# A change to a kernel

A Trainium2 kernel in raw Bass. Each change is traced through the code before it is run; then its result is given, and at the end why.

## The inputs

From the reference program:

~~~python
kernel_name = 'mk_early_fusion_d2_tok_img1024_r4_685913'
~~~

The reference program's inputs, by name, type and shape:

~~~text
x: float32 [16, 3, 96, 96]
txt: float32 [16, 128, 256]
L0_tok_cls_token: float32 [1, 1, 256]
L0_tok_cls_pos_embedding: float32 [1, 1, 256]
L0_tok_ln1_g: float32 [768]
L0_tok_ln1_b: float32 [768]
L0_tok_W: float32 [768, 256]
L0_tok_bias: float32 [256]
L0_tok_ln2_g: float32 [256]
L0_tok_ln2_b: float32 [256]
L0_attn_W_in: float32 [256, 560]
L0_attn_b_in: float32 [560]
L0_attn_A_log: float32 [16]
L0_attn_W_out: float32 [256, 256]
L0_attn_b_out: float32 [256]
L0_ffn_macro_w: float32 [256, 4]
L0_ffn_micro_w: float32 [4, 256, 2]
L0_ffn_gate_w: float32 [8, 256, 512]
L0_ffn_up_w: float32 [8, 256, 512]
L0_ffn_down_w: float32 [8, 512, 256]
L1_attn_Wq: float32 [256, 256]
L1_attn_bq: float32 [256]
L1_attn_Wk: float32 [256, 256]
L1_attn_bk: float32 [256]
L1_attn_Wv: float32 [256, 256]
L1_attn_bv: float32 [256]
L1_attn_Wf: float32 [256, 256]
L1_attn_bf: float32 [256]
L1_ffn_w1: float32 [4, 256, 1024]
L1_ffn_b1: float32 [4, 1024]
L1_ffn_w2: float32 [4, 1024, 256]
L1_ffn_b2: float32 [4, 256]
L1_ffn_wr: float32 [256, 4]
L1_ffn_br: float32 [4]
~~~

## The kernel

This version passes the check below. Parts that the changes do not touch are left out, as marked.

~~~python
from contextlib import ExitStack
import numpy as np
import concourse.bass as bass
from concourse import mybir
F32 = mybir.dt.float32
BF16 = mybir.dt.bfloat16
F16 = mybir.dt.float16
I32 = mybir.dt.int32
U32 = mybir.dt.uint32
ALU = mybir.AluOpType
ACT = mybir.ActivationFunctionType
AX = mybir.AxisListType.X
AXS = [mybir.AxisListType.X, mybir.AxisListType.XY]
P = 128
BATCH, TEXT, D = 16, 128, 256
GRID, PATCH, CH = 6, 16, 3
IMG = GRID * GRID + 1
SEQ = IMG + TEXT
# ... lines 19 to 21 left out
PER = 3
# ... lines 23 to 71 left out
GRAM, ROOT = 256, 64.0
# ... lines 73 to 96 left out
    def link(self, ins):
        ins.then_inc(self.sem, 1)
        if self.loop is None:
            self.n += 1
            self.eng.wait_ge(self.sem, self.n)
        else:
            self.loop[1] += 1
            self.eng.wait_ge(self.sem, self.loop[0] * self.loop[2] + (self.n + self.loop[1]))
# ... lines 105 to 125 left out
def batch_cols(view, t, rows):
# ... lines 127 to 129 left out
    part = view[:, :, bass.ds((t - BATCH) * (PER * SEQ), PER * SEQ)]
    return part.rearrange("p k (b s) -> p k b s", s=SEQ)[:, :, 0:nb, 0:IMG]
# ... lines 132 to 135 left out
def build(nc, txt, patches, wtok, cols, rows_a, consts, pe_table, wsmall, w0, wattn, rows_f, w1, wsmall1,
          b2rows, out):
    with ExitStack() as ctx:
# ... lines 139 to 180 left out
        PS = ctx.enter_context(nc.psum_tensor("PS", [P, 8, 512], F32))
# ... lines 182 to 187 left out
        k_ident = cst[:, 0:P]
# ... lines 189 to 338 left out
        dve_done = sem("dve_done")
# ... lines 340 to 371 left out
        count_psum = sem("count_psum")
# ... lines 373 to 476 left out
        def keep_clock(n, bank):
            for _ in range(n):
                nc.tensor.matmul(PS[:, bank, 0:P], onesb[:, :], onesb[:, :], start=True, stop=True)
        def pe_count(pe, done):
            pe.wait_ge(choice_ready, done + 1)
            flat = ohb.rearrange("p g t -> p (g t)")
            nc.tensor.matmul(PS[:, 7, 0:4 * NT], upper[:, :], flat, start=True, stop=True)
            nc.tensor.matmul(PS[:, 7, 128:128 + 4 * NT], onesb[:, :], flat, start=True, stop=True)\
                .then_inc(count_psum, 1)
# ... lines 486 to 577 left out
            chain.link(nc.vector.tensor_tensor_scan(flat(upto), k_reset, counted(P), 0.0, ALU.mult, ALU.add))
            n_of = upto[:, :, NT - 1:NT].broadcast_to([P, 4, NFULL])
            full = raf[:, 0:4 * NFULL].rearrange("p (g k) -> p g k", g=4)
            chain.link(nc.vector.tensor_tensor(full, n_of, k_fill[:, :, :], ALU.is_gt))
            tl, st = sm[:, 0:4], sm[:, 4:8]
            over_tokens = lambda ap: ap.unsqueeze(2).broadcast_to([P, 4, NT])
            chain.link(nc.vector.tensor_reduce(tl, full[:, :, 1:NFULL:2], AX, ALU.add))
            chain.link(nc.vector.tensor_reduce(odd, full[:, :, 0:NFULL:2], AX, ALU.add))
            chain.link(nc.vector.tensor_tensor_scan(st[:, 1:4], onesf[:, 0:3], tl[:, 0:3], 0.0, ALU.mult, ALU.add))
            chain.link(nc.vector.tensor_tensor(odd, odd, tl, ALU.subtract))
            chain.link(nc.vector.tensor_scalar(sm[:, 8:16], sm[:, 0:8], float(T1), None, ALU.mult))
            chain.link(nc.vector.tensor_tensor_scan(so[:, 1:4], onesf[:, 0:3], odd[:, 0:3], 0.0, ALU.mult, ALU.add))
            chain.link(nc.vector.tensor_tensor(moved, sl, paired, ALU.add))
            chain.link(nc.vector.scalar_tensor_tensor(out=moved, in0=so, scalar=-float(P), in1=moved, op0=ALU.mult,
                                                      op1=ALU.subtract))
            chain.link(nc.vector.tensor_tensor(upto, upto, of_tile, ALU.subtract))
            chain.link(nc.vector.tensor_tensor(before_, in_tile, upto, ALU.add))
            chain.link(nc.vector.tensor_tensor(upto, before_, over_tokens(paired), ALU.is_ge))
            last = 2 * pairs + singles - 1
            chain.link(nc.vector.scalar_tensor_tensor(out=upto, in0=over_tokens(moved), scalar=float(P * last), in1=upto,
                                                      op0=ALU.add, op1=ALU.mult))
            chain.link(nc.vector.tensor_tensor(before_, before_, over_tokens(sl), ALU.add))
            chain.link(nc.vector.tensor_tensor(before_, before_, upto, ALU.add))
            for c in range(choices):
                chain.link(nc.vector.tensor_tensor(total, oh[:, c], before_, ALU.mult))
                sum_over(chain, posf[:, c, :], total)
            slots_of = posf[:, 0:choices, :]
            row_of, first_of = low7[:, 0:choices, :], high7[:, 0:choices, :]
            chain.link(nc.vector.tensor_tensor(pos[:, 0:choices, :], slots_of,
                                               k_far.unsqueeze(1).broadcast_to([P, choices, NT]), ALU.add))
            chain.link(nc.vector.tensor_scalar(row_of, pos[:, 0:choices, :], P - 1, None, ALU.bitwise_and))
            nc.vector.tensor_scalar(minus[:, 0:choices, :], row_of, -1.0, None, ALU.mult).then_inc(rows_known, 1)
            chain.link(nc.vector.tensor_scalar(first_of, pos[:, 0:choices, :], -P, None, ALU.bitwise_and))
            n = choices * NT
            each = lambda ap, m: ap.rearrange("p c t -> p (c t)").unsqueeze(2).broadcast_to([P, n, m])
            along = lambda ap, m: ap.unsqueeze(1).broadcast_to([P, n, m])
            chain.link(nc.vector.tensor_tensor(intile[:, :, 2, :], each(first_of, tiles), along(slot_at[:, 0:tiles], tiles),
                                               ALU.is_equal))
            nc.vector.tensor_tensor(intile[:, :, 0, :], intile[:, :, 2, :],
                                    k_tile[:, 0:n].unsqueeze(2).broadcast_to([P, n, tiles]), ALU.mult)
            nc.vector.tensor_scalar(intile[:, :, 1, :], intile[:, :, 2, :], k_row, None, ALU.mult)
            for c0, c1 in row_pieces(done):
                nc.vector.tensor_tensor(inrow[:, c0:c1, :], each(row_of, P)[:, c0:c1],
                                        along(k_iota, P)[:, c0:c1], ALU.is_equal).then_inc(hot_ready, 1)
            sf, sg_ = tok[:, 0, 0:tiles], tok[:, 1, 0:singles]
            chain.link(nc.vector.tensor_scalar(st, st, 2.0, None, ALU.mult))
            chain.link(nc.vector.tensor_scalar(sf, k_slot[:, 0:tiles], st[:, 1:2], None, ALU.is_ge))
            for g in (2, 3):
                chain.link(nc.vector.scalar_tensor_tensor(out=sf, in0=k_slot[:, 0:tiles], scalar=st[:, g:g + 1],
                                                          in1=sf, op0=ALU.is_ge, op1=ALU.add))
            dve.wait_ge(map_psum, done + 1)
            tile_, row_, taken = (PS[:, 7, i * tiles:(i + 1) * tiles] for i in range(3))
            from_, to = (tok[:, i, 0:tiles] for i in (1, 2))
            chain.link(nc.vector.tensor_copy(from_, row_))
            nc.vector.scalar_tensor_tensor(out=source[:, 0:tiles], in0=tile_, scalar=float(P), in1=from_, op0=ALU.mult,
                                           op1=ALU.add).then_inc(source_ready, 1)
            dve.wait_ge(source_ready, done + 1)
            chain.link(nc.vector.scalar_tensor_tensor(out=from_, in0=tile_, scalar=float(P), in1=from_, op0=ALU.mult,
                                                      op1=ALU.add))
            dest_of_token(dve, chain, tiles, from_, to, taken)
            chain.link(nc.vector.tensor_copy(dest[:, 0:tiles], to))
            dve.sem_inc(dest_ready, 1)
            alone = slice(2 * pairs, 2 * pairs + singles)
            chain.link(nc.vector.tensor_scalar(so[:, 1:4], so[:, 1:4], -1.0, float(last), ALU.mult, ALU.add))
            chain.link(nc.vector.tensor_scalar(sg_, k_slot[:, alone], so[:, 1:2], None, ALU.is_le))
            for g in (2, 3):
                chain.link(nc.vector.scalar_tensor_tensor(out=sg_, in0=k_slot[:, alone], scalar=so[:, g:g + 1],
                                                          in1=sg_, op0=ALU.is_le, op1=ALU.add))
            chain.link(nc.vector.tensor_tensor(sf[:, alone], sf[:, alone], sg_, ALU.min))
            nc.vector.tensor_copy(slote[:, 0:tiles], sf).then_inc(slots_ready, 1)
        def pe_gram(pe):
            for e in range(G0 * E0):
                for u in range(2):
                    pe.wait_ge(w0_cast[(3 * e + u) // CAST], 16)
                    for n in range(KC * F0 // P):
                        part = w0_high(3 * e + u)[:, n * P:(n + 1) * P]
                        ins = nc.tensor.matmul(PS[:, 7, GRAM:GRAM + P], part, part, start=(e == 0 and u == 0 and n == 0),
                                               stop=(e == G0 * E0 - 1 and u == 1 and n == KC * F0 // P - 1))
            ins.then_inc(gram_psum, 1)
        def pe_gram1(pe):
            blocks = [e * W1N + n * P for e in range(E1) for n in range(KC * F1 // P)]
            for at_ in blocks:
                part = w1h[:, at_:at_ + P]
                ins = nc.tensor.matmul(PS[:, 7, GRAM:GRAM + P], part, part, start=(at_ == blocks[0]), stop=(at_ == blocks[-1]))
            ins.then_inc(gram_psum, 1)
        def dve_gram(dve, chain, layer):
            squares = rb.rearrange("p g t -> p (g t)")[:, 0:P]
            dve.wait_ge(gram_psum, layer + 1)
            chain.link(nc.vector.tensor_tensor(squares, PS[:, 7, GRAM:GRAM + P], k_ident, ALU.mult))
            return squares
        def dve_bound(dve, chain, weights, bound):
            chain.link(nc.vector.tensor_reduce(amax[:, 0:1], weights, AX, ALU.max,
                                               apply_absolute_value=True))
            bound(amax[:, 0:1])
            dve.sem_inc(amax_ready, 1)
        def dve_scale(dve, chain, layer):
            dve.wait_ge(amax_psum, layer + 1)
            top, scale_, un = amax[:, 2:3], hscale[:, 2 * layer:2 * layer + 1], hscale[:, 2 * layer + 1:2 * layer + 2]
            chain.link(nc.vector.tensor_reduce(top, PS[:, 5 - layer, 0:P], AX, ALU.max))
            if layer == 0:
                chain.link(nc.vector.tensor_scalar(un, top, float(D) / 2 ** 16, 1e-20, ALU.mult, ALU.max))
            else:
                chain.link(nc.vector.tensor_scalar(un, top, ROOT / 2, 1.0 / 2 ** 15, ALU.add, ALU.mult))
            chain.link(nc.vector.reciprocal(scale_, un))
            dve.sem_inc(scale_ready, 1)
        def pe_scale(pe, layer):
            pe.wait_ge(amax_ready, layer + 1)
            nc.tensor.matmul(PS[:, 5 - layer, 0:P], amax[:, 0:1].broadcast_to([P, P]), k_ident, start=True, stop=True)\
                .then_inc(amax_psum, 1)
        def slot_expert(pe, i, experts):
            return pe.value_load(slote[0:1, bass.ds(i, 1)], min_val=0, max_val=experts - 1)
        def expert_weights(w_, words, e):
            return w_.rearrange("p (e n) -> p e n", n=words)[:, bass.ds(e, 1), :].rearrange("p e n -> p (e n)")
        def pe_experts0(pe):
            def transpose_x(i, slot, j):
                pe.wait_ge(x_in[slot], landed0(i, slot, j))
                for k in range(KC):
                    for a in range(tiles0(i)):
                        ins = nc.tensor.transpose(PS[:, 7, (2 * k + a) * P:(2 * k + a + 1) * P],
                                                  xin[:, slot, a, k * P:(k + 1) * P], k_ident)
                ins.then_inc(x_tr, 1)
            def products_in(i, s, half, w_, slot):
                b = 2 * s + half
                if b == 0:
                    pe.wait_ge(x_lo, i + 1)
                if not (known(i, 0) and s == 0):
                    pe.wait_ge(h_ready, 4 * i + b - 1)
                tokens = P * tiles0(i)
                for u, done in ((0, gate_psum), (1, up_psum)):
                    for c in range(2):
                        n = 0
                        for k in range(KC):
                            off = in_w0(s * W0N + (u * KC + k) * F0 + (2 * half + c) * P)
                            for x_, at_ in ((xh, off), (xl, off), (xh, off + CW)):
                                ins = nc.tensor.matmul(PS[:, 2 * u + half, c * T1:c * T1 + tokens], w_[:, at_:at_ + P],
                                                       x_[:, slot, k, 0:tokens], start=(n == 0), stop=(n == 3 * KC - 1))
                                n += 1
                    ins.then_inc(done, 1)
            def single_in(i, s, w_, slot):
                if s == 0:
                    pe.wait_ge(x_lo, i + 1)
                pe.wait_ge(h_ready, step0(i, s) - 2)
                for u, done in ((0, gate_psum), (1, up_psum)):
                    n = 0
                    for k in range(KC):
                        off = in_w0(s * W0N + (u * KC + k) * F0)
                        for x_, at_ in ((xh, off), (xh, off + CW), (xl, off)):
                            ins = nc.tensor.matmul(PS[:, 2 * u + s, 0:F0], x_[:, slot, k, 0:P], w_[:, at_:at_ + F0],
                                                   start=(n == 0), stop=(n == 3 * KC - 1))
                            n += 1
                    ins.then_inc(done, 1)
            def transpose_h(i, s):
                pe.wait_ge(h_ready, step0(i, s))
                pe.wait_ge(hT_lo, step0(i, s) - 1)
                for c in range(F0 // P):
                    ins = nc.tensor.transpose(PS[:, TURN_BANK, c * P:(c + 1) * P],
                                              hh[:, s].rearrange("p c r -> p (c r)")[:, c * P:(c + 1) * P], k_ident)
                ins.then_inc(hT_psum, 1)
            def product_out(i, s, w_):
                pe.wait_ge(hT_lo, step0(i, s) if single0(i) else step0(i, 2 * s + 1))
                wait_from(pe, y_copied if s else y_begun, first0(i))
                for a in range(tiles0(i)):
                    for c in range(F0 // P):
                        off = in_w0(s * W0N + 2 * KC * F0 + c * D)
                        for n, (h_, at_) in enumerate(((hTh, off), (hTh, off + CW), (hTl, off))):
                            ins = nc.tensor.matmul(PS[:, Y_BANKS[s], a * D:(a + 1) * D], h_[:, s, c, a * P:(a + 1) * P],
                                                   w_[:, at_:at_ + D], start=(c == 0 and n == 0),
                                                   stop=(c == F0 // P - 1 and n == 2))
                ins.then_inc(y_done if s else y_half, 1)
            def weights(i):
                return expert_weights(w0x, 2 * E0 * W0N, slot_expert(pe, first0(i), G0))
            held = [None, None]
# ... lines 750 to 763 left out
            def tile(i, slot, j):
# ... lines 765 to 768 left out
                if known(i, 0):
                    transpose_x(0, 0, 0)
                    keep_clock(18, 6)
# ... lines 772 to 854 left out
        def dve_experts0(dve, chain):
# ... lines 856 to 875 left out
            def whole_y(i, slot):
                dve.wait_ge(y_done, i + 1)
                for a in range(tiles0(i)):
                    dve.wait_ge(y_begun, first0(i) + a + 1)
                    part = ybuf[:, slot, a, :].unsqueeze(1)
                    nc.vector.scalar_tensor_tensor(out=part, in0=PS[:, Y_BANKS[1], a * D:(a + 1) * D].unsqueeze(1),
                                                   scalar=wall[:, bass.ds(first0(i) + a, 1), 1], in1=part, op0=ALU.mult,
# ... lines 883 to 943 left out
        def pe_experts1(pe):
            def transpose_x(i, slot, j):
                pe.wait_ge(x1_in[slot], landed(i, slot, j))
                for k in range(KC):
                    for a in range(tiles_of(i)):
                        ins = nc.tensor.transpose(PS[:, 7, (2 * k + a) * P:(2 * k + a + 1) * P],
                                                  x1in[:, slot, a, k * P:(k + 1) * P], k_ident)
                ins.then_inc(x1_tr, 1)
            def products_in(i, s, w_, slot):
# ... lines 953 to 957 left out
                for c in range(4):
                    n = 0
                    for k in range(KC):
                        off = (s * KC + k) * F0 + c * P
                        for x_, part in ((x1h, w_[0]), (x1l, w_[0]), (x1h, w_[1])):
                            ins = nc.tensor.matmul(PS[:, 2 * s + c // 2, (c % 2) * T1:(c % 2) * T1 + tokens], part[:, off:off + P],
# ... lines 964 to 966 left out
            def product_out(i, s, w_):
# ... lines 968 to 970 left out
                for a in range(tiles_of(i)):
                    for c in range(4):
                        off = KC * F1 + (4 * s + c) * D
                        for n, (h_, part) in enumerate(((h1Th, w_[0]), (h1Th, w_[1]), (h1Tl, w_[0]))):
                            ins = nc.tensor.matmul(PS[:, 4 + a, 0:D], h_[:, s, c, a * P:(a + 1) * P], part[:, off:off + D],
# ... lines 976 to 982 left out
            def tile(i, slot, j):
                w_ = weights(i)
                if known(i, 0):
                    transpose_x(0, 0, 0)
                    keep_clock(18, 3)
# ... lines 988 to 1089 left out
            base_y(UNITS1 - 1, expert_of(UNITS1 - 1))
        def pool_slots1(pool):
            pool.wait_ge(rows_stored, 96)
            pool.wait_ge(source_ready, 2)
            def gather(n):
                u = unit_of(n)
                if u >= 2:
                    pool.wait_ge(x1_tr, u - 1)
                    pool.wait_ge(x1_w, u - 1)
                nc.gpsimd.indirect_dma_start(
                    out=x1in[:, u % 2, n - first_tile(u), :], out_offset=None, in_=xs1,
                    in_offset=bass.IndirectOffsetOnAxis(ap=source[:, n:n + 1], axis=0)).then_inc(x1_in[u % 2], 16)
            def send(i):
                if i == 0:
                    pool.wait_ge(sum_based, 64)
                    pool.wait_ge(dest_ready, 2)
                u = unit_of(i)
                if i and i == first_tile(u):
                    for before in range(first_tile(u - 1), i):
                        pool.wait_ge(y1_out[buffer_of(before)], 16 * uses_of(buffer_of(before), before + 1))
                pool.wait_ge(y1_copied, i + 1)
                nc.gpsimd.indirect_dma_start(
                    out=sum1, out_offset=bass.IndirectOffsetOnAxis(ap=dest[:, i:i + 1], axis=0),
                    in_=y1buf[:, u % 2, i - first_tile(u), :], in_offset=None, compute_op=ALU.add)\
                    .then_inc(y1_out[buffer_of(i)], 16)
            pool_slots(pool, TILES1, 8, gather, send)
        def sp_rest(sp):
            sp.wait_ge(pay_ready, 1)
            for t, n in ((0, 8), (8, 8), (BATCH, IT)):
                sp.wait_ge(pay_normed, t + n)
                sp.dma_start(xs0[t * P:(t + n) * P].rearrange("(t p) n -> p t n", p=P), pay[:, t:t + n, :])\
                    .then_inc(rows_stored, 16)
            sp.wait_ge(x_in[0], 32)
            for t, n in ((0, BATCH), (BATCH, IT)):
                sp.wait_ge(h_added, t + n)
                sp.dma_start(sum0[t * P:(t + n) * P].rearrange("(t p) n -> p t n", p=P), h[:, t:t + n, :])\
                    .then_inc(sum_based, 16)
            sp.wait_ge(rows_stored, 48)
            sp.wait_ge(map_psum, 1)
            sp.wait_ge(y_done, 2)
            sp.dma_start(wqk, wattn[:, 0:2 * KC * D]).then_inc(attn_loaded, 16)
            for i, w_ in enumerate((wvx, wfx)):
                from_ = wattn[:, (2 + i) * KC * D:(3 + i) * KC * D]
                sp.dma_start(w_[:, :, 0:D], from_.rearrange("p (k n) -> p k n", k=KC)).then_inc(attn_loaded, 16)
            sp.dma_start(tab, wattn[:, 4 * KC * D:NATT]).then_inc(attn_loaded, 16)
            sp.dma_start(wvx[:, :, PAY1:PAYV], wsmall1[:, 0:KC * E1].rearrange("p (k e) -> p k e", k=KC)).then_inc(attn_loaded, 16)
            sp.dma_start(rowsF.rearrange("p a n -> p (a n)"), rows_f.broadcast_to([P, 2 * D])).then_inc(attn_loaded, 16)
            sp.dma_start(small1, wsmall1).then_inc(small1_loaded, 16)
            for k in range(2):
                sp.wait_ge(y_out[k], moved0(k, SLOT0))
            for k, parts in enumerate(BACK):
                for t, n, step in parts:
                    tiles = slice(t, t + (n - 1) * step + 1, step)
                    sp.dma_start(h[:, tiles, :], sum0[0:TOKENS].rearrange("(t p) n -> p t n", p=P)[:, tiles, :])\
                        .then_inc(h_loaded[k], 16)
            sp_attention(sp)
            sp_layer1(sp)
        def act_rest(act, roots, normal):
            roots()
            act.wait_ge(scales_ready, 6)
            def norm_row(t):
                normal(pay[:, t, 0:D], h[:, t, :], t, P).then_inc(pay_normed, 1)
            for t in range(2):
                norm_row(t)
            act.wait_ge(logits_ready, 1)
            nc.scalar.activation(rb[:, :, :], ra[:, :, :], ACT.Sigmoid).then_inc(sig_ready, 1)
            for t in range(2, NT):
                norm_row(t)
            act_rows(act, 0, inrow0)
            act_experts0(act)
            act_attention(act, roots, normal)
            act_layer1(act, roots, normal)
        def pe_rest(pe):
            pe_gram(pe)
            pe_count(pe, 0)
            pe.wait_ge(rows_known, 1)
            keep_clock(32, 4)
            pe_slots(pe, 0, NT, SLOT0, inrow0, intile0)
            keep_clock(45, 4)
            pe.wait_ge(w0_added, 16 * W0C // CAST)
# ... lines 1170 to 1176 stand in the diff
        def pool_rest(pool):
            pool_slots0(pool)
            pool_attention(pool)
            pool_layer1(pool)
        def dve_rest(dve, chain, scales, newton):
            raw, tmp = rc[:, :, :], rb[:, :, :]
            dve.wait_ge(stats_ready, NT)
            for t in (NT - 2, NT - 1):
                ins = nc.vector.bn_aggr(mv[:, t, :], stats[:, t, 0, :])
            chain.link(ins)
            def off_mean():
                chain.link(nc.vector.tensor_tensor(tmp, over_tiles(mv[:, :, 0]), over_routes(sums[:, 0:NR]), ALU.mult))
                chain.link(nc.vector.tensor_tensor(raw, raw, tmp, ALU.subtract))
            scales(0, NT, off_mean)
            nc.vector.tensor_tensor(ra[:, :, :], raw, over_tiles(rstd[:, :]), ALU.mult).then_inc(logits_ready, 1)
            dve.wait_ge(logits_ready, 1)
            top, score, a, b = rc[:, 8, :], rc[:, 9, :], rc[:, 10, :], rc[:, 11, :]
            chain.link(nc.vector.tensor_scalar(rc[:, 0:4, :], ra[:, 0:4, :], SAT, None, ALU.min))
            first_max(chain, rc[:, 0:4, :], top, oh[:, 0], oh[:, 1], rc[:, 4:8, :])
            dve.wait_ge(sig_ready, 1)
            chain.link(nc.vector.tensor_reduce(score, rb[:, 0:4, :].rearrange("p g t -> p t g"), AX, ALU.max))
            chain.link(nc.vector.tensor_scalar(a, score, 1e-9, None, ALU.add))
            chain.link(nc.vector.reciprocal(a, a))
            chain.link(nc.vector.tensor_tensor(score, score, a, ALU.mult))
            u = ra[:, 0:2, :]
            micro = rb[:, 4:12, :].rearrange("p (g e) t -> p e g t", e=E0)
            for e in range(E0):
                chain.link(nc.vector.tensor_tensor(rc[:, 0:4, :], micro[:, e], oh[:, 0], ALU.mult))
                sum_over(chain, u[:, e, :], rc[:, 0:4, :])
            chain.link(nc.vector.tensor_tensor(a, u[:, 0, :], u[:, 1, :], ALU.add))
            chain.link(nc.vector.tensor_scalar(a, a, 1e-9, None, ALU.add))
            chain.link(nc.vector.reciprocal(a, a))
            chain.link(nc.vector.tensor_tensor(a, a, score, ALU.mult))
            for e in range(E0):
                chain.link(nc.vector.tensor_tensor(pay[:, :, D + e], u[:, e, :], a, ALU.mult))
            dve.sem_inc(pay_ready, 1)
            positions(dve, chain, 1, SLOT0, 0, inrow0, intile0, PAIRS0, SINGLES0)
            dve_bound(dve, chain, dve_gram(dve, chain, 0), lambda a_: None)
            dve_scale(dve, chain, 0)
            dve_experts0(dve, chain)
            dve_attention(dve, chain, newton)
            dve_layer1(dve, chain, newton)
        NF = 0
        def sp_attention(sp):
            sp.wait_ge(h_loaded[2], 16 * len(BACK[2]))
            sp.dma_start(b2all.rearrange("p a n -> p (a n)"), b2rows.broadcast_to([P, E1 * D])).then_inc(b2_loaded, 16)
        def heads(eng, body):
            for b in range(BATCH):
                body(b, b % 2)
        def bias_out(pe, e, parts=range(F1 // P)):
            n = 3 * parts[0]
            for c in parts:
                off = e * W1N + KC * F1 + c * D
                for g_, w_ in ((gbh, w1h), (gbh, w1l), (gbl, w1h)):
                    left = g_[:, e * (F1 // P) + c:e * (F1 // P) + c + 1].broadcast_to([P, P])
                    ins = nc.tensor.matmul(PS[:, C_BANKS[e // 2], (e % 2) * D:(e % 2 + 1) * D], left,
                                           w_[:, off:off + D], start=(n == 0), stop=(n == 3 * (F1 // P) - 1))
                    n += 1
            if e % 2 and n == 3 * (F1 // P):
                ins.then_inc(c_psum, 1)
        IMAGE_BANK = (6, 4)
        MIDDLE = (BATCH + 2, 4, 5, 6, 7)
        LATE = (*range(8, BATCH), *range(BATCH + 3, NT))
        AGGREGATED = (range(0, 3), range(3, 6), range(6, 9), (*range(9, 11), BATCH, BATCH + 1), (*range(11, 13), BATCH + 2, BATCH + 3))
        LAST_STATS = (13, 14, 15, NT - 2, NT - 1)
        IMAGE_BIAS = (1, 2, 3, 7, 8, 9)
        IMAGE_BESIDE = {4: 2, 8: 3, 9: 4, 10: 5}
        ADDED_TEXT = [b + 1 + b // PER for b in range(BATCH)]
        ADDED_IMAGE = [(PER + 1) * (n + 1) for n in range(IT - 1)] + [NT]
        def pe_attention(pe):
            def image(n):
                pe.wait_ge(xi_ready, n + 1)
                for k in range(KC):
                    ins = nc.tensor.transpose(PS[:, IMAGE_BANK[n], k * P:(k + 1) * P], xnF[:, 2 + n, k * P:(k + 1) * P],
                                              k_ident)
                ins.then_inc(xi_tr, 1)
            def beside(n):
                pe.wait_ge(xi_ready, n + 1)
                for k in range(KC):
                    ins = nc.tensor.transpose(PS[:, 7, BESIDE + k * P:BESIDE + (k + 1) * P], xnF[:, 2 + n, k * P:(k + 1) * P],
                                              k_ident)
                return ins
            def text(b, slot):
# ... lines 1260 to 1262 left out
                for k in range(KC):
                    ins = nc.tensor.transpose(PS[:, 7, k * P:(k + 1) * P], xnF[:, slot, k * P:(k + 1) * P], k_ident)
# ... lines 1265 to 1297 left out
            def transpose_p(b):
                part = b % PER
# ... lines 1300 to 1302 left out
                nc.tensor.transpose(PS[:, 4, 0:P], pA[:, part, (part + 1) * IMG:(part + 1) * IMG + P], k_ident)
                nc.tensor.transpose(PS[:, 4, P:2 * P], pA[:, part, 0:P], k_ident)
                nc.tensor.transpose(PS[:, 4, 2 * P:3 * P], pB[:, part, :], k_ident).then_inc(pt_psum, 1)
            def values(b, slot):
                n, part = b // PER, b % PER
# ... lines 1308 to 1312 left out
                nc.tensor.matmul(PS[:, 6, 0:PAY1], pT2[:, part, :], vbi[:, n % 2, :], start=True, stop=False)
                nc.tensor.matmul(PS[:, 6, 0:PAY1], pT1[:, slot, :], vb[:, slot, :], start=False, stop=True).then_inc(pr_psum, 1)
                if part == PER - 1 or b == BATCH - 1:
# ... lines 1316 to 1320 left out
            def prepare_logits():
                pe.wait_ge(attn_loaded, 96)
                pe.wait_ge(small1_loaded, 16)
                for bank, w_ in ((3, wfx), (2, wvx)):
                    for c in range(KC):
                        for m in range(KC):
                            nc.tensor.transpose(PS[:, bank, (c * KC + m) * P:(c * KC + m + 1) * P], w_[:, m, c * P:(c + 1) * P],
                                                k_ident)
# ... lines 1329 to 1333 left out
                keep_clock(35, 7)
# ... lines 1335 to 1354 left out
                keep_clock(15, 7)
# ... lines 1356 to 1359 left out
            keep_clock(8, 5)
            project(0, 0)
            keep_clock(16, 5)
# ... lines 1363 to 1385 left out
        def act_attention(act, roots, normal):
# ... lines 1387 to 1412 left out
            def copy_pt(b):
                act.wait_ge(pt_psum, b + 1)
                part = b % PER
                to = (part + 1) * IMG
                nc.scalar.activation(pT2[0:to, part, :], PS[0:to, 4, P:2 * P], ACT.Copy)
                nc.scalar.activation(pT1[:, b % 2, :], PS[:, 4, 0:P], ACT.Copy)
                nc.scalar.activation(pTi[0:to, b // PER % 2, part * IMG:to], PS[0:to, 4, 2 * P:2 * P + IMG], ACT.Copy)\
# ... lines 1420 to 1614 left out
                if b in (6, 7):
                    norm_image(b - 2)
                if b == 6:
                    chain.link(nc.vector.tensor_tensor(newt, var, rstd, ALU.mult))
                    chain.link(nc.vector.tensor_tensor(old, over(mv[:, :, 0], E1), over_experts(sums1[:, 0:E1]), ALU.mult))
                    chain.link(nc.vector.tensor_tensor(old, old, over_experts(sums1[:, E1:2 * E1]), ALU.add))
                if b > 9:
                    moments(AGGREGATED[b - 10])
            def logit_base():
                dve.wait_ge(v_copied, BATCH)
                dve.wait_ge(vi_copied, IT)
                chain.link(nc.vector.tensor_tensor(raw1, base1, over(newt, E1), ALU.mult))
                chain.link(nc.vector.tensor_tensor(raw1, raw1, old, ALU.add))
            def add_image(n):
                r = tile_rows(BATCH + n)
                dve.wait_ge(bi_added, n + 1)
                dve.wait_ge(pr_psum, ADDED_IMAGE[n])
                hb = h[0:r, BATCH + n, :]
                nc.vector.tensor_copy(part1[0:r, :, BATCH + n:BATCH + n + 1], PS[0:r, 5, D:PAY1].unsqueeze(2))
                nc.vector.tensor_tensor(hb, PS[0:r, 5, 0:D], hb, ALU.add).then_inc(h3_added, 1)
            def stats_image(n):
                dve.wait_ge(h3_added, ADDED_IMAGE[n])
                nc.vector.bn_stats(stats[:, BATCH + n, 0, :], h[:, BATCH + n, :]).then_inc(stats_ready, 1)
            def moments(tiles):
                for t in tiles:
                    ins = nc.vector.bn_aggr(mv[:, t, :], stats[:, t, 0, :])
                chain.link(ins)
            old = ra[:, 0:4, :]
            for b in range(BATCH - 1):
                batch(b, b % 2)
            maxima(BATCH - 1)
            logit_base()
            quotients(BATCH - 1, 1)
            add_text(BATCH - 2, 0)
            add_image(IT - 2)
            stats_image(IT - 2)
            add_text(BATCH - 1, 1)
            add_image(IT - 1)
            stats_image(IT - 1)
            chain.link(nc.vector.tensor_tensor(raw1, raw1, part1, ALU.add))
        def sp_layer1(sp):
            for t, n in ((0, BATCH), (BATCH, IT)):
                sp.wait_ge(h3_added, ADDED_TEXT[BATCH - 1] if t == 0 else ADDED_IMAGE[IT - 1])
                sp.dma_start(sum1[t * P:(t + n) * P].rearrange("(t p) n -> p t n", p=P), h[:, t:t + n, :])\
                    .then_inc(sum_based, 16)
            sp.wait_ge(pay_ready, 2)
            for t, n in ((0, 8), (8, 8), (BATCH, IT)):
                sp.wait_ge(pay_normed, NT + t + n)
                sp.dma_start(xs1[t * P:(t + n) * P].rearrange("(t p) n -> p t n", p=P), pay1[:, t:t + n, :])\
                    .then_inc(rows_stored, 16)
            summed(sp)
        def act_layer1(act, roots, normal):
            act.wait_ge(scales_ready, 11)
            def norm_row(t):
                normal(pay1[:, t, 0:D], h[:, t, :], t, P).then_inc(pay_normed, 1)
            for t in range(6):
                norm_row(t)
            act.wait_ge(logits_ready, 3)
            nc.scalar.activation(rb[:, 0, :], rb[:, 1, :], ACT.Exp).then_inc(sig_ready, 1)
            for t in range(6, NT):
                norm_row(t)
            act.wait_ge(c_psum, 3)
            nc.scalar.activation(csum, PS[:, 6, 0:D], ACT.Copy)
            nc.scalar.activation(rest1[:, 0:2, :].rearrange("p e n -> p (e n)"), PS[:, C_BANKS[0], :], ACT.Copy)
            nc.scalar.activation(rest1[:, 2:4, :].rearrange("p e n -> p (e n)"), PS[:, C_BANKS[1], :], ACT.Copy)\
                .then_inc(c_copied, 1)
            act_rows(act, 1, inrow1)
            act_experts1(act)
            summed(act)
            for i in range(1, PER):
                store_image(nc.scalar, i)
        def pe_layer1(pe):
            pe.wait_ge(small1_loaded, 16)
            def biases_rest():
                pe.wait_ge(b2_loaded, 16)
                for e in range(E1):
                    ins = nc.tensor.matmul(PS[:, 6, 0:D], onesf[0:1, :], b2all[0:1, e, :], start=(e == 0), stop=(e == E1 - 1))
                ins.then_inc(c_psum, 1)
            bias_out(pe, 0, range(F1 // P // 2, F1 // P))
            for e in range(1, E1):
# ... lines 1695 to 1702 stand in the diff
            pe_slots(pe, 1, TOPK * NT, SLOT1, inrow1, intile1)
            keep_clock(40, 3)
            pe.wait_ge(slots_ready, 2)
# ... lines 1706 to 1712 stand in the diff
        def dve_layer1(dve, chain, newton):
            dve.wait_ge(stats_ready, 2 * NT)
            for t in LAST_STATS:
                ins = nc.vector.bn_aggr(mv[:, t, :], stats[:, t, 0, :])
            chain.link(ins)
            lg, l2 = ra[:, 0:4, :], ra[:, 4:8, :]
            def off_mean():
                chain.link(nc.vector.tensor_tensor(l2, over(mv[:, :, 0], E1), over_experts(sums1[:, 0:E1]), ALU.mult))
                chain.link(nc.vector.tensor_tensor(raw1, raw1, l2, ALU.subtract))
            newton(0, NT, off_mean)
            chain.link(nc.vector.tensor_tensor(lg, raw1, over(rstd, E1), ALU.mult))
            nc.vector.tensor_tensor(lg, lg, over_experts(c_br), ALU.add).then_inc(logits_ready, 1)
            dve.wait_ge(logits_ready, 2)
            v1, v2 = ra[:, 8, :], ra[:, 9, :]
            first_max(chain, lg, v1, oh[:, 0], rc[:, 0:4, :], rc[:, 4:8, :])
            chain.link(nc.vector.scalar_tensor_tensor(out=l2, in0=oh[:, 0], scalar=-1e30, in1=lg, op0=ALU.mult, op1=ALU.add))
            first_max(chain, l2, v2, oh[:, 1], rc[:, 0:4, :], rc[:, 4:8, :])
            nc.vector.tensor_tensor(rb[:, 1, :], v2, v1, ALU.subtract).then_inc(logits_ready, 1)
            dve.wait_ge(sig_ready, 2)
            ga, gb_ = gates[:, 0, :], gates[:, 1, :]
            chain.link(nc.vector.tensor_scalar(ra[:, 10, :], rb[:, 0, :], 1.0, None, ALU.add))
            chain.link(nc.vector.reciprocal(ga, ra[:, 10, :]))
            chain.link(nc.vector.tensor_tensor(gb_, ga, rb[:, 0, :], ALU.mult))
            chain.link(nc.vector.tensor_tensor(rb[:, 4:8, :], oh[:, 0], over(ga, 4), ALU.mult))
            chain.link(nc.vector.tensor_tensor(rb[:, 8:12, :], oh[:, 1], over(gb_, 4), ALU.mult))
            chain.link(nc.vector.tensor_tensor(rb[:, 4:8, :], rb[:, 4:8, :], rb[:, 8:12, :], ALU.add))
            chain.link(nc.vector.tensor_copy(pay1[:, :, D:PAY1], rb[:, 4:8, :].rearrange("p g t -> p t g")))
            dve.sem_inc(pay_ready, 1)
            positions(dve, chain, TOPK, SLOT1, 1, inrow1, intile1, PAIRS1, SINGLES1)
            def add_bias(a_):
                chain.link(nc.vector.tensor_reduce(amax[:, 3:4], c_b1c, AX, ALU.max, apply_absolute_value=True))
                chain.link(nc.vector.scalar_tensor_tensor(out=a_, in0=a_, scalar=float(D) / (2 * ROOT), in1=amax[:, 3:4],
                                                          op0=ALU.mult, op1=ALU.add))
            dve_bound(dve, chain, dve_gram(dve, chain, 1), add_bias)
            def rest_of_outputs():
                dve.wait_ge(c_copied, 1)
                pairs_, whole = y1buf[:, 0], y1buf[:, 1, 0, :]
                chain.link(nc.vector.tensor_tensor(pairs_, rest1[:, 0:2, :], rest1[:, 2:4, :], ALU.add))
                chain.link(nc.vector.tensor_tensor(whole, pairs_[:, 0, :], pairs_[:, 1, :], ALU.add))
                chain.link(nc.vector.tensor_tensor(whole, whole, csum, ALU.add))
                chain.link(nc.vector.tensor_tensor(rest1[:, :, :], whole.unsqueeze(1).broadcast_to([P, E1, D]), rest1[:, :, :],
                                                   ALU.subtract))
            rest_of_outputs()
            dve_experts1(dve, chain)
        @block.sync
        def _(sp):
            sp.dma_start(pt[0:IPAD, 0:2, :], patches[0:2].rearrange("j r f -> r j f")).then_inc(patches_loaded[0], 16)
            sp.dma_start(cst[:, :], consts).then_inc(consts_loaded, 16)
            sp.dma_start(ccols[:, 0:20], cols).then_inc(cols_loaded, 16)
            for g in (1, 2):
                if g == 2:
                    sp.dma_start(wt, wtok).then_inc(wt_loaded, 16)
                sp.dma_start(pt[0:IPAD, 2 * g:2 * g + 2, :], patches[2 * g:2 * g + 2].rearrange("j r f -> r j f"))\
                    .then_inc(patches_loaded[g], 16)
            sp.dma_start(rows.rearrange("p a n -> p (a n)"), rows_a.broadcast_to([P, 6 * D])).then_inc(rows_loaded, 16)
            sp.dma_start(petab[0:IPAD, :], pe_table).then_inc(rows_loaded, 16)
            for q in range(2):
                sp.dma_start(h[:, 8 * q:8 * q + 8, :], txt[8 * q:8 * q + 8].rearrange("b s d -> s b d"))\
                    .then_inc(text_loaded[q], 16)
            sp.dma_start(wsm[:, :], wsmall).then_inc(wsm_loaded, 16)
            sp_rest(sp)
            store_out(sp)
        @block.gpsimd
        def _(pool):
            nc.gpsimd.memset(onesb[:, :], 1.0).then_inc(consts_ready, 1)
            nc.gpsimd.memset(onesf[:, :], 1.0).then_inc(consts_ready, 1)
            nc.gpsimd.memset(xT[:, :, BATCH * SEQ:], 0.0).then_inc(consts_ready, 1)
            pool.wait_ge(consts_ready, 3)
            nc.gpsimd.memset(h[96:P, BATCH:NT, :], 0.0).then_inc(consts_ready, 1)
            pool.wait_ge(consts_ready, PADS)
            nc.gpsimd.memset(groups[:, :], 0.0).then_inc(consts_ready, 1)
            pool.wait_ge(consts_ready, PADS + 1)
            for g in range(SG):
                nc.gpsimd.memset(groups[32 * g:32 * g + 32, g:g + 1], 1.0).then_inc(consts_ready, 1)
                pool.wait_ge(consts_ready, PADS + 2 + g)
            pool.wait_ge(consts_loaded, 16)
            nc.gpsimd.tensor_scalar(spare[:, :], k_slot, float(P), float(TOKENS), ALU.mult, ALU.add).then_inc(consts_ready, 1)
            nc.gpsimd.tensor_scalar(slot_at[:, :], k_slot, float(P), None, ALU.mult)
            nc.gpsimd.tensor_copy(k_tile[:, NT:TOPK * NT], k_tile[:, 0:NT])
            pool.wait_ge(consts_ready, PADS + 2 + SG)
# ... lines 1793 to 1823 left out
        def _(act):
# ... lines 1825 to 1873 left out
            def move_text(n):
                g, b = n // 2, PER * (n % 2)
                act.wait_ge(bcd_psum, n + 1)
                for to, q in ((sD, 2), (sC, 1)):
                    part = to[32 * g:32 * g + 32, b * SEQ:(b + PER) * SEQ].rearrange("p (b s) -> p b s", s=SEQ)[:, :, IMG:SEQ]
                    ins = nc.scalar.activation(part, PS[32 * q:32 * q + 32, BCD_TEXT[n], 0:PER * TEXT]
# ... lines 1880 to 1942 left out
        def _(pe):
            def tr_patch(j):
# ... lines 1945 to 1947 left out
                for half in range(2):
                    for c in range(3):
                        ins = nc.tensor.transpose(PS[:, 1 + 2 * (j % 2) + half, c * IPAD:(c + 1) * IPAD],
                                                  pt[0:IPAD, j, (3 * half + c) * P:(3 * half + c + 1) * P],
                                                  k_ident[0:IPAD, 0:IPAD])
# ... lines 1953 to 1963 left out
            keep_clock(55, 7)
# ... lines 1965 to 1971 left out
            def tr_text(i):
# ... lines 1973 to 1977 left out
                for b in range(2):
                    for k in range(KC):
                        ins = nc.tensor.transpose(PS[:, i % 4, (b * KC + k) * P:(b * KC + k + 1) * P],
                                                  xnt[:, 2 * i + b, k * P:(k + 1) * P], k_ident)
# ... lines 1982 to 2000 left out
            for c in range(KC):
                for m in range(KC):
                    nc.tensor.transpose(PS[:, 7, (c * KC + m) * P:(c * KC + m + 1) * P], wout[:, m, c * P:(c + 1) * P], k_ident)
# ... lines 2004 to 2012 left out
            for j in range(IT):
# ... lines 2014 to 2019 left out
                for k in range(KC):
                    ins = nc.tensor.transpose(PS[:, IMAGE_TR[j], k * P:(k + 1) * P], xni[:, j, k * P:(k + 1) * P], k_ident)
# ... lines 2022 to 2099 left out
            keep_clock(8, 5)
# ... lines 2101 to 2113 left out
        def _(dve):
# ... lines 2115 to 2220 left out
            for n in range(6):
                g, b = n // 2, PER * (n % 2)
                dve.wait_ge(bcd_psum, n + 1)
                part = sB[32 * g:32 * g + 32, b * SEQ:(b + PER) * SEQ].rearrange("p (b s) -> p b s", s=SEQ)[:, :, IMG:SEQ]
                nc.vector.tensor_scalar(part, PS[0:32, BCD_TEXT[n], 0:PER * TEXT].rearrange("p (b s) -> p b s", s=TEXT),
# ... lines 2226 to 2268 left out
            for lo, hi, at_, cc in ((0, IMG, 0, by_batch(cI, IMG)), (IMG, SEQ, SB * IMG, by_batch(sC, SEQ)[:, :, IMG:SEQ])):
                nc.vector.tensor_tensor(sA[0:96, at_:at_ + SB * (hi - lo)].rearrange("p (b s) -> p b s", b=SB),
# ... lines 2271 to 2408 left out
~~~

## The check

Each version is built for the chip and then run in the instruction-level simulator with its race detector on. The run must end, and the outputs must be finite and agree with the reference within bounds. A version can fail by a data race, a semaphore race, a deadlock, NaN or inf, wrong values, a read of memory that it has not written, or a refusal by the build. The simulator fills memory that was never written with NaN and refuses most reads of bytes that still belong to an earlier tile.

## Change 1, to the kernel above

~~~diff
--- before.py
+++ after.py
@@ -1170,7 +1170,7 @@
             pe.wait_ge(slots_ready, 1)
             pe.wait_ge(dest_ready, 1)
             pe_scale(pe, 0)
-            keep_clock(30, 6)
+            keep_clock(12, 6)
             pe_experts0(pe)
             pe_attention(pe)
             pe_layer1(pe)
@@ -1695,8 +1695,8 @@
                 pe.wait_ge(*w1_whole(e))
                 bias_out(pe, e)
             pe.wait_ge(*w1_landed(E1 - 1))
+            pe_count(pe, 1)
             pe_gram1(pe)
-            pe_count(pe, 1)
             biases_rest()
             pe.wait_ge(rows_known, 2)
             keep_clock(50, 3)
@@ -1706,7 +1706,7 @@
             pe.wait_ge(dest_ready, 2)
             pe_scale(pe, 1)
             pe.wait_ge(c_copied, 1)
-            keep_clock(45, 3)
+            keep_clock(10, 3)
             pe_experts1(pe)
         def pool_layer1(pool):
             pool_slots1(pool)
~~~

### Trace

1. The diff, in order.
   - `pe_rest`: `keep_clock(30, 6)` becomes `keep_clock(12, 6)`. It touches bank 6, columns 0:128.
   - `pe_layer1`: `pe_count(pe, 1)` moves from after `pe_gram1(pe)` to before it. Both write bank 7. The semaphores are `choice_ready`, `count_psum` and `gram_psum`.
   - `pe_layer1`: `keep_clock(45, 3)` becomes `keep_clock(10, 3)`. It touches bank 3, columns 0:128.

2. Do the shorter `keep_clock` runs remove ordering? The body is only `nc.tensor.matmul(PS[:, bank, 0:P], onesb, onesb, start=True, stop=True)`, with no wait and no increment. The waits above, `dest_ready`, `pe_scale` and `c_copied`, all stay. Fewer throw-away products into the same banks give no new access, so these two hunks change only time.

3. Do the bytes in bank 7 overlap after the move? IT = 16/3 rounded up = 6 and NT = 22, so 4*NT = 88. Counts take columns 0:88 and 128:216. Gram takes `GRAM:GRAM + P` = 256:384. The byte ranges are disjoint.

4. Can one group's start flag spoil the other? By the Trainium skill's PSUM page, a starting matmul clears written-bits for its whole bank in the quadrants written, not data. Each count product is a single start/stop matmul. The gram accumulates from `at_ == blocks[0]` to `blocks[-1]` with no count product in between, in either order. Gram's start clears the bits of the count columns, but their data stays and nothing accumulates on them. The values hold.

5. Can the move deadlock? `pe_count(pe, 1)` waits `choice_ready` >= 2, which the vector side's layer-1 choice must supply. The printed vector chain before it needs `stats_ready`, `logits_ready` and `sig_ready` 2; the scalar engine gives that last one before its `c_psum` 3 wait. `gram_psum` 2 is awaited only in `dve_gram(dve, chain, 1)`, after `positions(...)`. Neither needs gram to run first. The increment of `choice_ready` is in left-out lines, but the wait sat ahead of `biases_rest` before too. No cycle arises from the printed lines.

6. Does each semaphore keep its meaning? `count_psum` still gets one increment from the second count product, and `gram_psum` one from the last gram product. They are separate semaphores, each raised in PE order, so no wait can be met by another's increment.

7. Who reads bank 7 after `count_psum` rises? In `positions`, `tensor_tensor_scan(flat(upto), k_reset, counted(P), ...)` takes `counted(P)`. Its definition is left out; the count products are at columns 0 and 128 = P, so it is the view at 128:216. `in_tile` is used later in `tensor_tensor(before_, in_tile, upto, ALU.add)`, and presumably views columns 0:88. These are VectorE reads of bank 7, all 128 partitions.

8. What does PE do meanwhile? Previously gram came before the counts; after `count_psum` PE ran `biases_rest` in bank 6, stopped at `rows_known` 2, then used bank 3. `pe_slots` touched bank 7 only after `rows_known`, which DVE raises after those reads. Now `pe_gram1` follows the increment at once. Its loop is E1 = 4 experts (`rest1[:, 2:4]`, `c_psum` pairs) times KC*F1/P blocks. With F1/P = 8 (`product_out` takes s in halves of 4 chunks) and KC = 2, that is 64 products into bank 7, 128 columns each.

9. Is there a wait between? `pe_gram1` holds none, and no DVE-to-PE semaphore stands between `count_psum` and its first matmul. At about 56 ns each, 64 products last over 3 µs, while DVE wakes on `count_psum` and scans bank 7. PE write and DVE read meet in the same bank and all four quadrants. The PSUM page says such an overlap is a collision whatever the columns, and that colliding reads return wrong data.

10. Does the passing code take care over this? Layer 0 has `pe_gram(pe)` then `pe_count(pe, 0)`, then `keep_clock(32, 4)` in another bank after `rows_known`. The `BCD_TEXT` reads split one bank between ACT and DVE by quadrants 1 and 2 against 0. `dve_gram` reads bank 7 while PE is held at `pe_scale` by `amax_ready`. The moved order breaks that pattern.

11. Weighing: the keep-clock hunks, semaphores, bits and bytes close. What remains is step 9, unordered PE writes and DVE reads of bank 7, met in layer 1 right after `count_psum` reaches 2. The overlap is likely on any schedule. The forecast is a PSUM bank conflict; the remaining doubt is the unseen lines of `positions`.

Verdict before the run: it fails with a data race (chance of passing: 22 in 100).

### Result

The version failed with a data race.

~~~text
PsumBankConflict: PSUM bank conflict (core 0): DVE READ(PS) and the earlier PE WRITE(PS) both use PSUM bank 7, partitions 0-31, and nothing orders them: the earlier instruction is PE instruction #2918 and engine DVE is only synchronized with PE instructions through #2896.
Prior Instruction I-8788 :  PE Matmult out=[dt.float32@PS_set+3840:[[4096, 128], [1, 128]]] in=[dt.float16@X_set+33408:[[49152, 128], [1, 128]], dt.float16@X_set+33408:[[49152, 128], [1, 128]]] start_tensor_calc=False stop_tensor_calc=False tile_size=(128, 128) tile_position=(0, 0) 
Current Instruction I-13938 : DVE TensorScalarPtr wait:S[count_psum]>=2 out=[dt.float32@rc_set+176:[[264, 128], [1, 88]]] in=[dt.float32@cst_set+278:[[693, 128], [1, 88]], 0, dt.float32@PS_set+3712:[[4096, 128], [1, 88]]] op0=AluOpType.mult reverse0=False op1=AluOpType.add reverse1=False apply_transpose=False is_tensor_scalar_addr=False is_scalar_tensor_tensor=True is_tensor_tensor_scan=True negate_second_output=False  update:S[dve_done]++1
~~~

## Trying a fix

Step 9 found this. PS_set+3840 = 7*512 + GRAM is `pe_gram1`'s PE write #2918; PS_set+3712 = 7*512 + P is DVE's scan, synchronized with PE only through #2896. Gram must follow DVE's last count read, which `rows_known` 2 proves; the early counts can stay.

~~~diff
--- before.py
+++ after.py
@@ -1697,7 +1697,7 @@
             pe.wait_ge(*w1_landed(E1 - 1))
             pe_count(pe, 1)
-            pe_gram1(pe)
             biases_rest()
             pe.wait_ge(rows_known, 2)
+            pe_gram1(pe)
             keep_clock(50, 3)
             pe_slots(pe, 1, TOPK * NT, SLOT1, inrow1, intile1)
~~~

The scan and the `before_` sum precede the `rows_known` increment in DVE's linked chain, so gram starts after both. The next printed bank 7 reads wait for `map_psum`, likely raised in `pe_slots`, after gram. `gram_psum` is awaited only after `positions`, so no cycle forms, and no count changes. Columns 256:384 hold through `pe_slots` as before. The remaining risk is a left-out bank 7 reader on the scalar side. Chance of passing: 90 in 100.

The patched version passed the check.

The run confirms that the bank conflict is gone and that the new order ends with correct values; the patched version was not run on a chip. The patch cures the fault and keeps `pe_count(pe, 1)` early, but gives up gram's overlap with DVE's work before `rows_known` 2. "Gram must follow DVE's last count read" is too strong: inside bank 7 it could also precede the counts, and another free bank would do. That `before_` reads the counts rests on the left-out view `in_tile`. Neither shortened `keep_clock` was tested alone.

## Why change 1 failed

By the Trainium skill's PSUM page, two engines may not use one bank and quadrant at the same time, even at different columns. Before the change the gram products preceded the counts. Matmuls complete in program order, so the wait for `count_psum` covered gram too.

On a chip, accesses that overlap raise `PSUM_COLLISION`, status 1004, and colliding reads mostly return wrong data. This kernel on a chip: not run.

The trace in hindsight. The forecast was right; steps 8 and 9 decided it, and both hold. Step 7 inferred `counted(P)` from the count product's columns, and the message's offset and width settle it. Its `in_tile` view stays a guess, since the message does not show it. The eight F1 chunks in step 8 were also inferred.

Step 5's `choice_ready` increment lies in left-out lines. The patched version ran to its end with `pe_count(pe, 1)` still ahead of gram, so that wait is met and the early counts were not the fault by themselves. No second fault showed.

To carry over. When matmul groups are reordered on TensorE, check which PSUM bank the products now issued after a semaphore increment write, and whether the engine released by it may still be reading or writing that bank in the same 32-partition quadrants, even at other columns.
